# Moving the per-group row-max split from GpSimd to VectorE, with its place in the half-step schedule

A Trainium2 kernel in raw Bass, reviewed for correctness before it was run.

## The reference

~~~python
import numpy as np
import jax
import jax.numpy as jnp
def _softmax(x, axis=-1):
    return jax.nn.softmax(x, axis=axis)
def _gelu(x):
    return jax.nn.gelu(x, approximate=True)
def _silu(x):
    return jax.nn.silu(x)
def _sigmoid(x):
    return jax.nn.sigmoid(x)
def _layernorm(x, axis=-1, eps=1e-05):
    m = jnp.mean(x, axis=axis, keepdims=True)
    v = jnp.var(x, axis=axis, keepdims=True)
    return (x - m) / jnp.sqrt(v + eps)
def _scatter_add(tgt, idx, src, axis=0):
    return tgt.at[idx].add(src)
def _segment_sum(src, seg, n):
    return jax.ops.segment_sum(src, seg, n)
kernel_name = 'mk_seq_postln_d2_jaxref_r8_7caa44'
def setup_inputs(seed: int=0):
    np.random.seed(seed)
    _w = jnp.asarray
    def _L0_attn_setup():
        import jax, jax.numpy as jnp
        import numpy as np
        EMBED_DIM = 128
        NUM_HEADS = 16
        HEAD_DIM = EMBED_DIM // NUM_HEADS
        ROPE_BASE = 10000.0
        def rotate_half(x):
            d = x.shape[-1] // 2
            x1, x2 = (x[..., :d], x[..., d:])
            return jnp.concatenate((-x2, x1), axis=-1)
        key = jax.random.key(seed)
        k_x, k_wqkv, k_bqkv, k_wo, k_bo = jax.random.split(key, 5)
        C = EMBED_DIM
        x = jax.random.normal(k_x, (4, 256, C), dtype=jnp.float32)
        s = 1.0 / np.sqrt(C)
        W_qkv = jax.random.uniform(k_wqkv, (C, 3 * C), minval=-s, maxval=s, dtype=jnp.float32)
        b_qkv = jax.random.uniform(k_bqkv, (3 * C,), minval=-s, maxval=s, dtype=jnp.float32)
        W_out = jax.random.uniform(k_wo, (C, C), minval=-s, maxval=s, dtype=jnp.float32)
        b_out = jax.random.uniform(k_bo, (C,), minval=-s, maxval=s, dtype=jnp.float32)
        return {'x': x, 'W_qkv': W_qkv, 'b_qkv': b_qkv, 'W_out': W_out, 'b_out': b_out}
    _L0_attn_in = _L0_attn_setup()
    def _L0_ffn_setup():
        import jax, jax.numpy as jnp
        import numpy as np
        B, S, H = (2, 128, 128)
        E, F = (16, 64)
        G, TOPK_G, TOPK = (4, 2, 4)
        N_SHARED = 2
        ROUTE_SCALE = 1.0
        FS = N_SHARED * F
        def _gate(x, w_gate):
            T = x.shape[0]
            scores = jax.nn.sigmoid(x @ w_gate.T)
            sv = scores.reshape(T, G, E // G)
            group_scores = jax.lax.top_k(sv, 2)[0].sum(-1)
            top_groups = jax.lax.top_k(group_scores, TOPK_G)[1]
            allowed = jnp.zeros((T, G), dtype=bool).at[jnp.arange(T)[:, None], top_groups].set(True)
            masked = jnp.where(allowed[:, :, None], sv, -jnp.inf).reshape(T, E)
            _, idx = jax.lax.top_k(masked, TOPK)
            w = jnp.take_along_axis(scores, idx, axis=1)
            w = w / (w.sum(-1, keepdims=True) + 1e-06) * ROUTE_SCALE
            return (w, idx)
        def _swiglu(x, w1, w3, w2):
            return jax.nn.silu(x @ w1.T) * (x @ w3.T) @ w2.T
        key = jax.random.key(seed)
        ks = jax.random.split(key, 8)
        scale = 0.02
        return {'hidden_states': jax.random.normal(ks[0], (B, S, H), dtype=jnp.float32), 'w_gate': jax.random.normal(ks[1], (E, H), dtype=jnp.float32) * scale, 'w1_e': jax.random.normal(ks[2], (E, F, H), dtype=jnp.float32) * scale, 'w3_e': jax.random.normal(ks[3], (E, F, H), dtype=jnp.float32) * scale, 'w2_e': jax.random.normal(ks[4], (E, H, F), dtype=jnp.float32) * scale, 'w1_s': jax.random.normal(ks[5], (FS, H), dtype=jnp.float32) * scale, 'w3_s': jax.random.normal(ks[6], (FS, H), dtype=jnp.float32) * scale, 'w2_s': jax.random.normal(ks[7], (H, FS), dtype=jnp.float32) * scale}
    _L0_ffn_in = _L0_ffn_setup()
    def _L1_attn_setup():
        import jax, jax.numpy as jnp
        import numpy as np
        INV_SQRT_M = 1.0 / np.sqrt(256.0).astype(np.float32)
        def _kernel_features(x, random_matrix):
            x_proj = jnp.einsum('bhsd,dm->bhsm', x, random_matrix)
            return (jax.nn.elu(x_proj) + 1.0) * INV_SQRT_M
        key = jax.random.key(seed)
        ks = jax.random.split(key, 7)
        B, S, D, H, M = (4, 512, 128, 16, 32)
        hd = D // H
        std = 1.0 / np.sqrt(D)
        return {'x': jax.random.normal(ks[0], (B, S, D), jnp.float32), 'Wq': jax.random.normal(ks[1], (D, D), jnp.float32) * std, 'bq': jnp.zeros((D,), jnp.float32), 'Wk': jax.random.normal(ks[2], (D, D), jnp.float32) * std, 'bk': jnp.zeros((D,), jnp.float32), 'Wv': jax.random.normal(ks[3], (D, D), jnp.float32) * std, 'bv': jnp.zeros((D,), jnp.float32), 'Wo': jax.random.normal(ks[4], (D, D), jnp.float32) * std, 'bo': jnp.zeros((D,), jnp.float32), 'random_matrix': jax.random.normal(ks[5], (hd, M), jnp.float32)}
    _L1_attn_in = _L1_attn_setup()
    def _L1_ffn_setup():
        import jax, jax.numpy as jnp
        import numpy as np
        TOP_K = 2
        EPS = 1e-06
        key = jax.random.key(seed)
        ks = jax.random.split(key, 6)
        B_, T, D = (8, 256, 128)
        E, R_ = (8, 16)
        scale = 1.0 / np.sqrt(D)
        x = jax.random.normal(ks[0], (B_, T, D), dtype=jnp.float32)
        W = jax.random.normal(ks[1], (D, D), dtype=jnp.float32) * scale
        b = jax.random.normal(ks[2], (D,), dtype=jnp.float32)
        R = jax.random.normal(ks[3], (E, D), dtype=jnp.float32) * scale
        A = jax.random.normal(ks[4], (E, R_, D), dtype=jnp.float32) * scale
        B = jax.random.normal(ks[5], (D, R_), dtype=jnp.float32)[None] * jnp.ones((E, 1, 1), jnp.float32)
        B = jax.random.normal(ks[5], (E, D, R_), dtype=jnp.float32) * (1.0 / np.sqrt(R_))
        return {'x': x, 'W': W, 'b': b, 'R': R, 'A': A, 'B': B}
    _L1_ffn_in = _L1_ffn_setup()
    _d = {'L0_attn_x': _L0_attn_in['x'], 'L0_attn_W_qkv': _L0_attn_in['W_qkv'], 'L0_attn_b_qkv': _L0_attn_in['b_qkv'], 'L0_attn_W_out': _L0_attn_in['W_out'], 'L0_attn_b_out': _L0_attn_in['b_out'], 'L0_ffn_w_gate': _L0_ffn_in['w_gate'], 'L0_ffn_w1_e': _L0_ffn_in['w1_e'], 'L0_ffn_w3_e': _L0_ffn_in['w3_e'], 'L0_ffn_w2_e': _L0_ffn_in['w2_e'], 'L0_ffn_w1_s': _L0_ffn_in['w1_s'], 'L0_ffn_w3_s': _L0_ffn_in['w3_s'], 'L0_ffn_w2_s': _L0_ffn_in['w2_s'], 'L1_attn_Wq': _L1_attn_in['Wq'], 'L1_attn_bq': _L1_attn_in['bq'], 'L1_attn_Wk': _L1_attn_in['Wk'], 'L1_attn_bk': _L1_attn_in['bk'], 'L1_attn_Wv': _L1_attn_in['Wv'], 'L1_attn_bv': _L1_attn_in['bv'], 'L1_attn_Wo': _L1_attn_in['Wo'], 'L1_attn_bo': _L1_attn_in['bo'], 'L1_attn_random_matrix': _L1_attn_in['random_matrix'], 'L1_ffn_W': _L1_ffn_in['W'], 'L1_ffn_b': _L1_ffn_in['b'], 'L1_ffn_R': _L1_ffn_in['R'], 'L1_ffn_A': _L1_ffn_in['A'], 'L1_ffn_B': _L1_ffn_in['B']}
    _x0 = _d['L0_attn_x']
    _d['L0_attn_x'] = jax.random.normal(jax.random.fold_in(jax.random.key(seed), 1), (4, 512, 128), dtype=_x0.dtype)
    del _x0
    return _d
def reference(L0_attn_x, L0_attn_W_qkv, L0_attn_b_qkv, L0_attn_W_out, L0_attn_b_out, L0_ffn_w_gate, L0_ffn_w1_e, L0_ffn_w3_e, L0_ffn_w2_e, L0_ffn_w1_s, L0_ffn_w3_s, L0_ffn_w2_s, L1_attn_Wq, L1_attn_bq, L1_attn_Wk, L1_attn_bk, L1_attn_Wv, L1_attn_bv, L1_attn_Wo, L1_attn_bo, L1_attn_random_matrix, L1_ffn_W, L1_ffn_b, L1_ffn_R, L1_ffn_A, L1_ffn_B):
    def _L0_attn_ref(x, W_qkv, b_qkv, W_out, b_out):
        import jax, jax.numpy as jnp
        import numpy as np
        EMBED_DIM = 128
        NUM_HEADS = 16
        HEAD_DIM = EMBED_DIM // NUM_HEADS
        ROPE_BASE = 10000.0
        def rotate_half(x):
            d = x.shape[-1] // 2
            x1, x2 = (x[..., :d], x[..., d:])
            return jnp.concatenate((-x2, x1), axis=-1)
        B, T, C = x.shape
        H, Dh = (NUM_HEADS, HEAD_DIM)
        qkv = (x @ W_qkv + b_qkv).reshape(B, T, 3, H, Dh).transpose(2, 0, 3, 1, 4)
        q, k, v = (qkv[0], qkv[1], qkv[2])
        inv_freq = 1.0 / ROPE_BASE ** (jnp.arange(0, Dh, 2, dtype=jnp.float32) / Dh)
        freqs = jnp.arange(T, dtype=jnp.float32)[:, None] * inv_freq[None, :]
        emb = jnp.concatenate((freqs, freqs), axis=-1)
        cos, sin = (jnp.cos(emb), jnp.sin(emb))
        q = q * cos + rotate_half(q) * sin
        k = k * cos + rotate_half(k) * sin
        scale = 1.0 / np.sqrt(Dh)
        attn = jax.nn.softmax(jnp.einsum('bhqd,bhkd->bhqk', q, k) * scale, axis=-1)
        out = jnp.einsum('bhqk,bhkd->bhqd', attn, v)
        out = out.transpose(0, 2, 1, 3).reshape(B, T, C)
        return out @ W_out + b_out
    def _L0_ffn_ref(hidden_states, w_gate, w1_e, w3_e, w2_e, w1_s, w3_s, w2_s):
        import jax, jax.numpy as jnp
        import numpy as np
        B, S, H = (2, 128, 128)
        E, F = (16, 64)
        G, TOPK_G, TOPK = (4, 2, 4)
        N_SHARED = 2
        ROUTE_SCALE = 1.0
        FS = N_SHARED * F
        def _gate(x, w_gate):
            T = x.shape[0]
            scores = jax.nn.sigmoid(x @ w_gate.T)
            sv = scores.reshape(T, G, E // G)
            group_scores = jax.lax.top_k(sv, 2)[0].sum(-1)
            top_groups = jax.lax.top_k(group_scores, TOPK_G)[1]
            allowed = jnp.zeros((T, G), dtype=bool).at[jnp.arange(T)[:, None], top_groups].set(True)
            masked = jnp.where(allowed[:, :, None], sv, -jnp.inf).reshape(T, E)
            _, idx = jax.lax.top_k(masked, TOPK)
            w = jnp.take_along_axis(scores, idx, axis=1)
            w = w / (w.sum(-1, keepdims=True) + 1e-06) * ROUTE_SCALE
            return (w, idx)
        def _swiglu(x, w1, w3, w2):
            return jax.nn.silu(x @ w1.T) * (x @ w3.T) @ w2.T
        shape = hidden_states.shape
        x = hidden_states.reshape(-1, H)
        weights, idx = _gate(x, w_gate)
        combine = (jax.nn.one_hot(idx, E, dtype=x.dtype) * weights[..., None]).sum(1)
        g = jax.nn.silu(jnp.einsum('th,efh->tef', x, w1_e))
        u = jnp.einsum('th,efh->tef', x, w3_e)
        routed = jnp.einsum('tef,ehf,te->th', g * u, w2_e, combine)
        shared = _swiglu(x, w1_s, w3_s, w2_s)
        return (routed + shared).reshape(shape)
    def _L1_attn_ref(x, Wq, bq, Wk, bk, Wv, bv, Wo, bo, random_matrix):
        import jax, jax.numpy as jnp
        import numpy as np
        INV_SQRT_M = 1.0 / np.sqrt(256.0).astype(np.float32)
        def _kernel_features(x, random_matrix):
            x_proj = jnp.einsum('bhsd,dm->bhsm', x, random_matrix)
            return (jax.nn.elu(x_proj) + 1.0) * INV_SQRT_M
        B, S, D = x.shape
        hd, M = random_matrix.shape
        H = D // hd
        q = (x @ Wq + bq).reshape(B, S, H, hd).transpose(0, 2, 1, 3)
        k = (x @ Wk + bk).reshape(B, S, H, hd).transpose(0, 2, 1, 3)
        v = (x @ Wv + bv).reshape(B, S, H, hd).transpose(0, 2, 1, 3)
        q_prime = _kernel_features(q, random_matrix)
        k_prime = _kernel_features(k, random_matrix)
        kv = jnp.einsum('bhsm,bhsd->bhmd', k_prime, v)
        k_sum = k_prime.sum(axis=2)
        out = jnp.einsum('bhsm,bhmd->bhsd', q_prime, kv)
        normalizer = jnp.einsum('bhsm,bhm->bhs', q_prime, k_sum)[..., None]
        normalizer = jnp.maximum(normalizer, 1e-06)
        out = out / normalizer
        out = out.transpose(0, 2, 1, 3).reshape(B, S, D)
        return out @ Wo + bo
    def _L1_ffn_ref(x, W, b, R, A, B):
        import jax, jax.numpy as jnp
        import numpy as np
        TOP_K = 2
        EPS = 1e-06
        base_out = jnp.einsum('btd,od->bto', x, W) + b
        logits = jnp.einsum('btd,ed->bte', x, R)
        gate = jax.nn.softmax(logits, axis=-1)
        E = gate.shape[-1]
        _, idx = jax.lax.top_k(gate, TOP_K)
        mask = jax.nn.one_hot(idx, E, dtype=gate.dtype).sum(axis=-2)
        gate = gate * mask
        gate = gate / (gate.sum(axis=-1, keepdims=True) + EPS)
        h = jnp.einsum('btd,erd->bter', x, A)
        gh = gate[..., None] * h
        lora_out = jnp.einsum('bter,eor->bto', gh, B)
        return base_out + lora_out
    x = L0_attn_x
    x = _layernorm(x + _L0_attn_ref(x, L0_attn_W_qkv, L0_attn_b_qkv, L0_attn_W_out, L0_attn_b_out), axis=-1)
    x = _layernorm(x + _L0_ffn_ref(x, L0_ffn_w_gate, L0_ffn_w1_e, L0_ffn_w3_e, L0_ffn_w2_e, L0_ffn_w1_s, L0_ffn_w3_s, L0_ffn_w2_s), axis=-1)
    x = _layernorm(x + _L1_attn_ref(x, L1_attn_Wq, L1_attn_bq, L1_attn_Wk, L1_attn_bk, L1_attn_Wv, L1_attn_bv, L1_attn_Wo, L1_attn_bo, L1_attn_random_matrix), axis=-1)
    x = _layernorm(x + _L1_ffn_ref(x, L1_ffn_W, L1_ffn_b, L1_ffn_R, L1_ffn_A, L1_ffn_B), axis=-1)
    return x
_drawn_inputs = setup_inputs
def setup_inputs(seed=0):
    import zlib
    import numpy as np
    out = dict(_drawn_inputs(seed))
    spreads = {'L1_attn_bq': (0.0, 0.371),
     'L1_attn_bk': (0.0, 0.648),
     'L1_attn_bv': (0.0, 0.1),
     'L1_attn_bo': (0.0, 0.1)}
    factors = {'L0_ffn_w_gate': 3.929,
     'L0_ffn_w1_e': 5.153,
     'L0_ffn_w3_e': 4.19,
     'L0_ffn_w2_e': 3.74,
     'L0_ffn_w3_s': 3.48,
     'L0_ffn_w2_s': 2.922}
    for name, (base, spread) in spreads.items():
        noise = np.random.default_rng([zlib.crc32(name.encode()), seed]).standard_normal(out[name].shape)
        drawn = base * np.exp(spread * noise) if base else spread * noise
        out[name] = jnp.asarray(drawn.astype(out[name].dtype))
    for name, factor in factors.items():
        out[name] = (out[name] * factor).astype(out[name].dtype)
    return out
~~~

## The kernel before

This version passed the check below.

Parts that the change does not touch are left out, as marked.

~~~python
from contextlib import ExitStack
import numpy as np
import concourse.bass as bass
from concourse import mybir
P = 128
F32 = mybir.dt.float32
BF16 = mybir.dt.bfloat16
ALU = mybir.AluOpType
ACT = mybir.ActivationFunctionType
X = mybir.AxisListType.X
NB, T, D = 4, 512, 128
NT = T // P
H, DH = 16, 8
HG = 4
NG = H // HG
GROUPS = NB * NG
KROW = 96
AHEAD = 2 * HG * NT + 4
E0, F0, EP = 16, 64, 8
E1, R1 = 8, 16
M1 = 32
HW = HG * DH
KVW = HW + 1
LN_EPS = 1e-5
TWO_ONES = float(np.array([0x3F803F80], np.uint32).view(np.float32)[0])
EARLY = dict(w_kq=4 * D, b_rope=4, cos=T, sin=T, w_v=D, ident=P, bv_row=D)
LATE = dict(w_out=D, bout_row=D, wg=E0, w1=E0 * F0, w3=E0 * F0, w2=EP * D, w1s=D, w3s=D, w2s=D, reset16=NT * E0,
# ... lines 28 to 35 left out
EARLY_AT, EARLY_N = columns(EARLY)
LATE_AT, LATE_N = columns(LATE)
def program(nc, x_in, xT_in, early_in, late_in, sel_in, identb_in, stack_dram, out):
    with ExitStack() as ctx:
        def sb(name, shape, dt=F32):
            return ctx.enter_context(nc.sbuf_tensor(name, shape, dt))
        def sem(name):
            return ctx.enter_context(nc.semaphore(name))
# ... lines 44 to 55 left out
        QS = [sb(f"QS{i}", [P, H, T], BF16) for i in range(2)]
        KS = [sb(f"KS{i}", [P, H, T], BF16) for i in range(2)]
        VA = [sb(f"VA{i}", [P, NT, H, 32]) for i in range(2)]
        probs = sb("probs", [P, 2, HG, T])
        OU = sb("OU", [P, 2, NG, T])
        negmax = sb("negmax", [P, 4, HG * NT])
        maxrem = sb("maxrem", [P, 2, HG * NT])
        maxq = sb("maxq", [P, 2, 3, HG * NT], BF16)
        maxp = sb("maxp", [3 * HG * NT, 2, P], BF16)
        rden = sb("rden", [P, NT, H])
# ... lines 66 to 77 left out
        VK = sb("VK", [P, NT, NG, KVW])
        KVB = sb("KVB", [P, 2, NG, HW])
# ... lines 80 to 88 left out
        QF = A1.rearrange("p (i c t) -> p i c t", i=2, c=NT)
        KF = B1[:, 0:4 * T].rearrange("p (n f) -> p n f", n=NT)
# ... lines 91 to 97 left out
        psum = ctx.enter_context(nc.psum_tensor("psum", [P, 8, 512], F32))
        ps = [psum[:, i, :] for i in range(8)]
        x_ld, res_ld, rope_ld, table_ld, early_ld, late_ld, init_pool, init_dve = (
            sem(n) for n in ("x_ld", "res_ld", "rope_ld", "table_ld", "early_ld", "late_ld", "init_pool", "init_dve"))
        sm_full, sm_free, s_full, exp_done, pv_done, o_evac = (
            sem(n) for n in ("sm_full", "sm_free", "s_full", "exp_done", "pv_done", "o_evac"))
        ps_full = [sem(f"ps_full{i}") for i in range(8)]
        rot0_done, rot_done, v_done, maxq_done, maxp_done, identb_ld = (
            sem(n) for n in ("rot0_done", "rot_done", "v_done", "maxq_done", "maxp_done", "identb_ld"))
        split_done = [sem(f"split_done{i}") for i in range(2)]
        parts_st = [sem(f"parts_st{i}") for i in range(2)]
        qk_ld = [sem(f"qk_ld{i}") for i in range(2)]
        qk_first = sem("qk_first")
        maxrow_ld = [sem(f"maxrow_ld{i}") for i in range(2)]
        attn_done, attnT_done, resT_done, x2T_done, x3T_done = (
            sem(n) for n in ("attn_done", "attnT_done", "resT_done", "x2T_done", "x3T_done"))
        sum_done = [sem(f"sum_done{k}") for k in range(4)]
        stat_done = [sem(f"stat_done{k}") for k in range(4)]
        rstd_done = [sem(f"rstd_done{k}") for k in range(4)]
        res_done = [sem(f"res_done{k}") for k in range(4)]
        expneg_done, cparts_done, cT_done = (sem(n) for n in ("expneg_done", "cparts_done", "cT_done"))
        tanh_done, gated_done, prod_done, hid_done, down_done = (
            sem(n) for n in ("tanh_done", "gated_done", "prod_done", "hid_done", "down_done"))
        dve_chain, pool_chain = (sem(n) for n in ("dve_chain", "pool_chain"))
        wr_done, row_done, kb_done, ks_ld, expq_done, qf_done, expk_done, kf_done, vk_done, kvb_done = (
            sem(n) for n in ("wr_done", "row_done", "kb_done", "ks_ld", "expq_done", "qf_done", "expk_done",
                             "kf_done", "vk_done", "kvb_done"))
        sums_done = [sem(f"sums_done{i}") for i in range(2)]
        floor_done, lh_done, lsub_done, lexp_done, gh_done, ghT_done, stored = (
            sem(n) for n in ("floor_done", "lh_done", "lsub_done", "lexp_done", "gh_done", "ghT_done", "stored"))
        bias_done = [sem(f"bias_done{k}") for k in range(4)]
        MISC = 7
        HALVES = GROUPS * NT * 2
        PAIRS = EP + 1
        last = NB - 1
        ropes = [("rope", b, m) for b in range(2) for m in range(4)]
        slots = [[] for _ in range(HALVES)]
        for b in range(NB):
            w = 32 * b
            for g in range(4):
                if 4 * b + g + 1 < GROUPS:
                    slots[max(0, w + 8 * g - 2)].append(("maxq", 4 * b + g + 1, 0))
                    slots[w + 8 * g].append(("max", 4 * b + g + 1, 0))
            if b + 1 < NB:
                slots[w + 2].append(("stacks", b + 1, 0))
                slots[w + 13].append(("val", b + 1, 0))
            if b + 2 < NB:
                for m, at in enumerate((7, 10, 17, 19)):
                    slots[w + at].append(("rope", b + 2, m))
                slots[w + 16].append(("split", b + 2, 0))
                slots[w + 24].append(("split", b + 2, 1))
                slots[w + 20].append(("store", b + 2, 0))
                slots[w + 28].append(("store", b + 2, 1))
            if b:
                for i, at in enumerate((1, 3, 5, 9)):
                    slots[w + at].append(("heads", b - 1, i))
                for kind, at in (("attnT", 12), ("proj", 15), ("norm", 24), ("resT", 26)):
                    slots[w + at].append((kind, b - 1, 0))
        slots[8].append(("late", 0, 0))
        for at, kind, b in ((1, "gate", 0), (16, "combine", 0), (17, "gate", 1), (31, "combine", 1)):
            slots[32 * last + at].append((kind, b, 0))
        beside = [[] for _ in range(NB * PAIRS + 12)]
        for at, kind, b, i in ((0, "gate", 2, 0), (0, "heads", 3, 0), (1, "heads", 3, 1), (2, "heads", 3, 2), (3, "heads", 3, 3),
                               (4, "attnT", 3, 0), (5, "wR", 0, 0), (5, "proj", 3, 0), (6, "wR", 0, 1), (7, "kb", 0, 0),
                               (7, "norm", 3, 0), (8, "combine", 2, 0), (8, "kb", 0, 1), (9, "resT", 3, 0),
                               (13, "gate", 3, 0), (20, "combine", 3, 0)):
            beside[at].append((kind, b, i))
        a_round = (("K", 0, 0), ("AT", 1, 0), ("K", 0, 1), ("Y1", 1, 0), ("K", 0, 2), ("ghT", 2, 0), ("K", 0, 3),
                   ("V", 0, 0), ("norm2", 1, 0), ("Y2", 2, 0), ("Q", 0, 0), ("Q", 0, 1), ("x3T", 1, 0), ("Q", 0, 2),
                   ("norm3", 2, 0), ("lg", 1, 0), ("Q", 0, 3), ("KV", 0, 0), ("O", 0, 1), ("O", 0, 0), ("OT", 0, 1),
                   ("OT", 0, 0))
        round_at = (4, 4, 5, 5, 5, 6, 6, 7, 7, 7, 8, 8, 9, 9, 9, 10, 10, 11, 12, 12, 12, 12)
        for n in range(NB):
            w = PAIRS * (n + 1)
            for at, kind in ((0, "chunk"), (1, "norm1"), (3, "x2T")):
                beside[w + at].append((kind, n, 0))
            if n + 1 < NB:
                for (kind, back, c), at in zip(a_round, round_at):
                    if n >= back:
                        beside[w + at].append((kind, n - back, c))
        layer2 = [s for one in beside[NB * PAIRS:] for s in one]
        del beside[NB * PAIRS:]
# ... lines 180 to 182 left out
        uses = [[] for _ in range(8)]
        in_misc = ("rope", "val", "max", "heads", "attnT", "proj", "resT", "gate", "combine", "wR", "kb", "x2T")
        uses[MISC] = [s for one in [[("val", 0, 0), ("max", 0, 0)]] + slots for s in one if s[0] in in_misc]
        for s in ropes:
            uses[s[2]].append(s)
        for i in range(NB * PAIRS):
            uses[i % 2].append(("gate_e", i, 0))
            uses[2 + i % 2].append(("up_e", i, 0))
            if i % PAIRS < EP:
                uses[4].append(("comb_e", i, 0))
        for b in range(NB):
            uses[5].append(("y_e", b, 0))
        bank_for = {"K": 2, "Q": 0, "V": 4, "KV": 5, "O": 5, "OT": 5, "AT": 7, "Y1": 4, "x3T": 7, "lg": 5, "ghT": 7, "Y2": 6, "x2T": 7}
        swap = 0
        for one in beside + [layer2]:
            for kind, b, c in one:
# ... lines 199 to 205 left out
                else:
                    bank = bank_for[kind] + (c % 2 if kind in ("K", "Q", "O", "OT") else 0)
                uses[bank].append((kind, b, c))
                if kind == "lg":
                    uses[7].append(("lh", b, 0))
        turn = {u: (bank, n) for bank in range(8) for n, u in enumerate(uses[bank])}
        def read_out(u):
# ... lines 213 to 216 left out
            return {"rope": (rot_done, 4 * (b - 1) + c + 1) if b else (rot0_done, c + 1), "val": (v_done, b + 1),
                    "max": (maxp_done, b + 1),
                    "heads": (attn_done, NT * b + c + 1), "attnT": (attnT_done, b + 1), "proj": (sum_done[0], b + 1),
                    "resT": (resT_done, b + 1), "gate": (expneg_done, b + 1), "combine": (cT_done, b + 1),
# ... lines 221 to 248 left out
        def _(sp):
# ... lines 250 to 281 left out
            for w in range(HALVES):
                for kind, a, m in slots[w]:
                    if kind == "max":
                        load_max(a)
                    if kind == "store":
# ... lines 287 to 289 left out
                sp.dma_start(bias_stack[i:i + 1, :, :], bias_parts[0:1, :, i, :]).then_inc(ks_ld, 16)
            for b in range(NB):
                sp.wait_ge(res_done[3], b + 1)
                sp.dma_start(out[b * T:(b + 1) * T, :].rearrange("(n p) d -> p n d", p=P),
                             outb[:, b * NT:(b + 1) * NT, :]).then_inc(stored, 16)
            sp.wait_ge(stored, 16 * NB)
        @block.gpsimd
        def _(pool):
            n = [0]
            def link(ins):
                n[0] += 1
                ins.then_inc(pool_chain, 1)
                pool.wait_ge(pool_chain, n[0])
            def tt(o, a, b, op):
                return nc.gpsimd.tensor_tensor(out=o, in0=a, in1=b, op=op)
            def rope_split(b, i):
                v = rot[:, 2 * i, :]
                pool.wait_ge(rot_done, 4 * (b - 1) + 2 * i + 2)
                pool.wait_ge(parts_st[i], 48 * b)
                link(tt(v, v, c_["cos"], ALU.mult))
                link(tt(rot[:, 2 * i + 1, :], rot[:, 2 * i + 1, :], c_["sin"], ALU.mult))
                link(tt(v, v, rot[:, 2 * i + 1, :], ALU.add))
                nc.gpsimd.tensor_scalar(parts[:, i, 0, :], v, 1.0, None, ALU.mult).then_inc(split_done[i], 1)
            def rest_split(b, i):
                v = rot[:, 2 * i, :]
                pool.wait_ge(split_done[i], 3 * b + 1)
                link(tt(v, v, parts[:, i, 0, :], ALU.subtract))
                nc.gpsimd.tensor_scalar(parts[:, i, 1, :], v, 1.0, None, ALU.mult).then_inc(split_done[i], 1)
                pool.wait_ge(split_done[i], 3 * b + 2)
                tt(parts[:, i, 2, :], v, parts[:, i, 1, :], ALU.subtract).then_inc(split_done[i], 1)
            def split_max(G):
                pool.wait_ge(sm_free, HG * NT * (G + 1))
                if G >= 2:
                    wait_full(pool, ("max", G - 2, 0))
                v, r, o = negmax[:, G % 4, :], maxrem[:, G % 2, :], maxq[:, G % 2, :, :]
                link(nc.gpsimd.tensor_scalar(o[:, 0, :], v, 1.0, None, ALU.mult))
                link(tt(r, v, o[:, 0, :], ALU.subtract))
                link(nc.gpsimd.tensor_scalar(o[:, 1, :], r, 1.0, None, ALU.mult))
                tt(o[:, 2, :], r, o[:, 1, :], ALU.subtract).then_inc(maxq_done, 1)
            def deviation(k, b):
                pool.wait_ge(stat_done[k], b + 1)
                link(nc.gpsimd.tensor_scalar(var[:, b, :], mv[:, b, :, 1], LN_EPS, None, ALU.add))
                tt(rstd[:, b, :], var[:, b, :], minus_half[:, :], ALU.pow).then_inc(rstd_done[k], 1)
            def add_row(name, k, b):
                v = res[:, b * NT:(b + 1) * NT, :]
                tt(v, v, c_[name].unsqueeze(1).to_broadcast([P, NT, D]), ALU.add).then_inc(bias_done[k], 1)
            def beside_pool(kind, a, m):
                if kind == "rope" and m % 2 == 1 and a:
                    rope_split(a, m // 2)
                if kind == "split":
                    rest_split(a, m)
                if kind == "maxq":
                    split_max(a)
                if kind == "norm":
                    deviation(0, a)
                if kind == "norm1":
                    deviation(1, a)
                if kind == "norm2":
                    deviation(2, a)
                if kind == "norm3":
                    deviation(3, a)
                if kind == "x2T":
                    pool.wait_ge(x2T_done, a + 1)
                    add_row("bo1_row", 2, a)
                if kind == "x3T":
                    pool.wait_ge(x3T_done, a + 1)
                    add_row("lb_row", 3, a)
            link(nc.gpsimd.memset(minus_half[:, :], -0.5))
            nc.gpsimd.memset(wide(KS[0], 64, KROW), 0.0).then_inc(init_pool, 1)
            pool.wait_ge(init_pool, 1)
            link(nc.gpsimd.memset(wide(QS[1], 64, KROW), 0.0))
            link(nc.gpsimd.memset(wide(KS[1], 64, KROW), 0.0))
            nc.gpsimd.memset(wide(KS[1], KROW, P), TWO_ONES).then_inc(init_pool, 1)
            pool.wait_ge(init_pool, 2)
            pool.wait_ge(table_ld, 16)
            beside_pool("rope", 1, 1)
            beside_pool("split", 1, 0)
            for i in range(2):
                link(nc.gpsimd.memset(VA[i][:, :, :, DH + 1:], 0.0))
                nc.gpsimd.memset(VA[i][:, :, :, DH:DH + 1], 1.0).then_inc(init_pool, 1)
                pool.wait_ge(init_pool, i + 3)
            beside_pool("rope", 1, 3)
            beside_pool("split", 1, 1)
            link(nc.gpsimd.memset(onesb[:, :], 1.0))
            nc.gpsimd.memset(VK[:, :, :, :], 1.0).then_inc(init_pool, 1)
            pool.wait_ge(init_pool, 5)
            for w in range(HALVES):
                for s in slots[w]:
                    beside_pool(*s)
                if w == 7:
                    pool.wait_ge(res_ld, 16)
                    pool.wait_ge(late_ld, 32)
                if w % 32 == 7:
                    add_row("bout_row", 0, w // 32)
# ... lines 384 to 387 left out
        def _(pe):
            mm = nc.tensor.matmul
            tr = nc.tensor.transpose
            def scores_for_max(u):
                G, i = divmod(u, HG * NT)
                b, h, qt = G // NG, HG * (G % NG) + i // NT, i % NT
                if i == 0 and G == 0:
                    pe.wait_ge(qk_first, 32)
                if i == 0 and (G == 1 or G and G % NG == 0):
                    pe.wait_ge(qk_ld[b % 2], 32 * (b // 2 + 1))
                if G == 0 and u >= 6:
                    pe.wait_ge(sm_free, u - 5)
                if G:
                    pe.wait_ge(sm_free, u - 3 if u < HG * NT + 2 else u - 1)
                mm(sm_bank(u)[:, :], QS[b % 2][0:KROW, h, qt * P:(qt + 1) * P], KS[b % 2][0:KROW, h, :],
                   start=True, stop=True).then_inc(sm_full, 1)
            def scores(w):
# ... lines 405 to 407 left out
                if w == 0:
                    pe.wait_ge(init_dve, 3)
                    pe.wait_ge(sm_free, HG * NT)
                if kt == 0 and hf == 0:
                    pe.wait_ge(maxrow_ld[G % 2], 16 * (G // 2 + 1))
                if w >= 2:
# ... lines 414 to 442 left out
            def beside_pe(kind, b, m):
# ... lines 444 to 497 left out
                if kind == "max":
                    pe.wait_ge(maxq_done, b + 1)
                    if b == 0:
                        pe.wait_ge(identb_ld, 16)
# ... lines 502 to 619 left out
            pe.wait_ge(exp_done, HALVES)
            pe.wait_ge(sm_free, GROUPS * HG * NT)
            for i in range(NB * PAIRS):
                b, p = divmod(i, PAIRS)
# ... lines 624 to 764 left out
        def _(dve):
            V = nc.vector
            n = [0]
            def link(ins):
                n[0] += 1
                ins.then_inc(dve_chain, 1)
# ... lines 771 to 842 left out
            def route(a):
                dve.wait_ge(expneg_done, a + 1)
                s = r3(1, E0)
                yield from after(V.tensor_scalar(rt[:, 0, :], rt[:, 0, :], 1.0, None, ALU.add))
                yield from after(V.reciprocal(rt[:, 1, :], rt[:, 0, :]))
                sg = rt[:, 1, :].rearrange("p (g e) -> p g e", e=4)
# ... lines 849 to 854 left out
                yield from after(V.tensor_reduce(out=gs[:, :, 0:4], in_=pr.rearrange("p (t g) e -> p t g e", g=4), axis=X,
                                                 op=ALU.max))
                m8 = r3(5, 8)
                for t in range(NT):
                    ins = V.max(m8[:, t, :], gs[:, t, :])
                yield from after(ins)
                yield from top(rt, gs, m8, 2, 8, 6, "reset8")
                allow = r3(6, 8)[:, :, 0:4]
                am1 = r3(11, 4)
                V.tensor_scalar(am1, allow, -1.0, None, ALU.add)
                mk = rt[:, 12, :].rearrange("p (t g e) -> p t g e", g=4, e=4)
                s44 = rt[:, 1, :].rearrange("p (t g e) -> p t g e", g=4, e=4)
                yield from after(tt(mk, s44, allow.unsqueeze(3).to_broadcast([P, NT, 4, 4]), ALU.mult))
                yield from after(tt(mk, mk, am1.unsqueeze(3).to_broadcast([P, NT, 4, 4]), ALU.add))
                masked = r3(12, E0)
                for t in range(NT):
                    ins = V.max(m8[:, t, :], masked[:, t, :])
                yield from after(ins)
                yield from top(rt, masked, m8, 4, E0, 13, "reset16")
                w = r3(18, E0)
                yield from after(tt(w, s, r3(13, E0), ALU.mult))
                tot = rt[:, 19, 0:NT]
                yield from after(V.reduce_sum(tot, w, X))
                yield from after(V.tensor_scalar(tot, tot, 1e-6, None, ALU.add))
                yield from after(V.reciprocal(tot, tot))
                yield from after(tt(w, w, tot.unsqueeze(2).to_broadcast([P, NT, E0]), ALU.mult))
                if a:
                    wait_full(dve, ("combine", a - 1, 0))
                yield from after(V.tensor_copy(cparts[:, :, 0:E0], w))
                yield from after(tt(w, w, cparts[:, :, 0:E0], ALU.subtract))
                yield from after(V.tensor_copy(cparts[:, :, E0:2 * E0], w))
                tt(cparts[:, :, 2 * E0:], w, cparts[:, :, E0:2 * E0], ALU.subtract).then_inc(cparts_done, 1)
                yield
            def lora_gates(b):
# ... lines 889 to 892 left out
                yield from after(V.reciprocal(tot, tot))
                yield from after(tt(gate8[:, :, :], e, tot.unsqueeze(2).to_broadcast([P, NT, E1]), ALU.mult))
                m8 = r3(5, 8, rl)
                for t in range(NT):
                    ins = V.max(m8[:, t, :], gate8[:, t, :])
                yield from after(ins)
                yield from top(rl, gate8[:, :, :], m8, 2, E1, 6, "reset8")
                yield from after(tt(gate8[:, :, :], gate8[:, :, :], r3(6, E1, rl), ALU.mult))
                yield from after(V.reduce_sum(tot, gate8[:, :, :], X))
                yield from after(V.tensor_scalar(tot, tot, 1e-6, None, ALU.add))
                yield from after(V.reciprocal(tot, tot))
                yield from after(tt(gate8[:, :, :], gate8[:, :, :], tot.unsqueeze(2).to_broadcast([P, NT, E1]), ALU.mult))
                dve.wait_ge(lh_done, b + 1)
                v = gh.rearrange("p n (e r) -> p n e r", r=R1)
                tt(v, v, gate8[:, :, :].unsqueeze(3).to_broadcast([P, NT, E1, R1]), ALU.mult).then_inc(gh_done, 1)
                yield
            def reduce_scores(u):
                G, i = divmod(u, HG * NT)
                dve.wait_ge(sm_full, u + 1)
                if i == 0 and G >= 4:
                    dve.wait_ge(maxq_done, G - 3)
                V.tensor_reduce(out=negmax[:, G % 4, i:i + 1], in_=sm_bank(u)[:, :], axis=X, op=ALU.max,
                                negate=True).then_inc(sm_free, 1)
            def split_max(G):
                dve.wait_ge(sm_free, HG * NT * (G + 1))
                if G >= 2:
                    wait_full(dve, ("max", G - 2, 0))
                v, r, o = negmax[:, G % 4, :], maxrem[:, G % 2, :], maxq[:, G % 2, :, :]
                yield from after(V.tensor_copy(o[:, 0, :], v))
                yield from after(tt(r, v, o[:, 0, :], ALU.subtract))
                yield from after(V.tensor_copy(o[:, 1, :], r))
                tt(o[:, 2, :], r, o[:, 1, :], ALU.subtract).then_inc(maxq_done, 1)
                yield
            def beside_dve(kind, a, m):
                u = (kind, a, m)
                if kind == "maxq" and a == 0:
                    urgent.insert(0, split_max(a))
                if kind == "rope" and a == 0:
                    wait_full(dve, u)
                    if m == 0:
                        dve.wait_ge(table_ld, 16)
                    V.scalar_tensor_tensor(out=rot[:, m, :], in0=bank_of(u)[:, :], scalar=c_["b_rope"][:, m:m + 1],
                                           in1=c_["cos"] if m % 2 == 0 else c_["sin"],
                                           op0=ALU.add, op1=ALU.mult).then_inc(rot0_done, 1)
                    if m % 2:
                        dve.wait_ge(rot0_done, m + 1)
                        i = m // 2
                        v = rot[:, m - 1, :]
                        link(tt(v, v, rot[:, m, :], ALU.add))
                        V.tensor_copy(parts[:, i, 0, :], v).then_inc(split_done[i], 1)
                        dve.wait_ge(split_done[i], 1)
                        link(tt(v, v, parts[:, i, 0, :], ALU.subtract))
                        V.tensor_copy(parts[:, i, 1, :], v).then_inc(split_done[i], 1)
                        dve.wait_ge(split_done[i], 2)
                        tt(parts[:, i, 2, :], v, parts[:, i, 1, :], ALU.subtract).then_inc(split_done[i], 1)
                if kind == "val":
                    wait_full(dve, u)
                    if a >= 2:
                        dve.wait_ge(pv_done, NG * NT * (a - 1))
                    tt(VA[a % 2][:, :, :, 0:DH], bank_of(u)[:, :].rearrange("p (t h d) -> p t h d", t=NT, d=DH),
                       c_["bv_row"].rearrange("p (h d) -> p h d", d=DH).unsqueeze(1).to_broadcast([P, NT, H, DH]),
                       ALU.add).then_inc(v_done, 1)
                if kind == "heads":
                    wait_full(dve, u)
                    if a >= 2 and m == 0:
                        wait_full(dve, ("attnT", a - 2, 0))
                    v = bank_of(u)[:, :].rearrange("p (h c) -> p h c", c=32)
                    link(V.reciprocal(rden[:, m, :], v[:, :, DH]))
                    tt(attn[:, a % 2, m, :].rearrange("p (h d) -> p h d", d=DH), v[:, :, 0:DH],
                       rden[:, m, :].unsqueeze(2).to_broadcast([P, H, DH]), ALU.mult).then_inc(attn_done, 1)
                if kind in ("proj", "Y1", "Y2"):
                    wait_full(dve, u)
                    k = {"proj": 0, "Y1": 2, "Y2": 3}[kind]
                    add_residual(k, a, bank_of(u)[:, :])
                    urgent.append(statistics(k, a))
                if kind == "chunk":
                    dve.wait_ge(down_done, (a + 1) * PAIRS)
                    add_residual(1, a, bank_of(("y_e", a, 0))[:, :])
                    urgent.append(statistics(1, a))
                if kind in ("norm", "norm1", "norm2", "norm3", "resT", "x2T", "x3T", "combine", "ghT"):
                    finish(kind in ("combine", "ghT"))
                if kind[:4] == "norm":
                    urgent.append(normalise(int(kind[4:] or 0), a))
                if kind == "gate":
                    routing.append(route(a))
                if kind == "kb":
                    wait_full(dve, u)
                    if m:
                        dve.wait_ge(kb_done, m)
                    V.tensor_scalar(bias_row[:, :], bank_of(u)[:, :], 1.0, None, ALU.add).then_inc(row_done, 1)
                    dve.wait_ge(row_done, m + 1)
                    v, o = bias_row[0:1, :], bias_parts[0:1, m, :, :]
                    link(V.tensor_copy(o[:, 0, :], v))
                    link(tt(v, v, o[:, 0, :], ALU.subtract))
                    link(V.tensor_copy(o[:, 1, :], v))
                    tt(o[:, 2, :], v, o[:, 1, :], ALU.subtract).then_inc(kb_done, 1)
                if kind == "K":
                    i = 4 * a + m
                    dve.wait_ge(expk_done, i + 1)
                    if a and m == 0:
                        wait_full(dve, ("KV", a - 1, 0))
                    V.scalar_tensor_tensor(out=KF[:, m, :], in0=ek_[:, i % 2, :], scalar=1.0, in1=bank_of(u)[:, :],
                                           op0=ALU.min, op1=ALU.max).then_inc(kf_done, 1)
                    step(3)
                if kind == "V":
# ... lines 998 to 1004 left out
                if kind == "Q":
                    i = 4 * a + m
                    dve.wait_ge(expq_done, i + 1)
                    if a >= 2 and m == 0:
                        wait_full(dve, ("O", a - 2, 0))
                    V.scalar_tensor_tensor(out=QF[:, a % 2, m, :], in0=eq_[:, i % 2, :], scalar=1.0, in1=bank_of(u)[:, :],
                                           op0=ALU.min, op1=ALU.max).then_inc(qf_done, 1)
                    step(3)
                if kind == "KV":
# ... lines 1014 to 1017 left out
                    own = c_["mask"].unsqueeze(1).to_broadcast([P, NG, HW])
                    tt(KVB[:, 1, :, :], own, kv[:, :, HW:KVW].to_broadcast([P, NG, HW]), ALU.mult)
                    tt(KVB[:, 0, :, :], kv[:, :, 0:HW], own, ALU.mult).then_inc(kvb_done, 1)
                    step(8)
                if kind == "OT" and m == 1:
                    wait_full(dve, u)
                    V.tensor_scalar(rt[:, 20, :], bank_of(u)[:, 0:NT * H], 256e-6, None, ALU.max).then_inc(floor_done, 1)
                    step(1)
                    dve.wait_ge(floor_done, a + 1)
                    link(V.reciprocal(rt[:, 21, :], rt[:, 20, :]))
                if kind == "OT" and m == 0:
                    wait_full(dve, u)
                    if a >= 2:
                        wait_full(dve, ("AT", a - 2, 0))
                    tt(attn[:, a % 2, :, :].rearrange("p t (h d) -> p t h d", d=DH),
                       bank_of(u)[:, :].rearrange("p (t h d) -> p t h d", t=NT, d=DH),
                       rt[:, 21, :].rearrange("p (t h) -> p t h", h=H).unsqueeze(3).to_broadcast([P, NT, H, DH]),
                       ALU.mult).then_inc(attn_done, 1)
                    step(8)
                if kind == "lg":
                    wait_full(dve, u)
                    lg = bank_of(u)[:, 0:NT * E1].rearrange("p (t e) -> p t e", e=E1)
                    mx = rl[:, 2, 0:NT]
                    link(V.tensor_reduce(out=mx, in_=lg, axis=X, op=ALU.max))
                    tt(r3(0, E1, rl), lg, mx.unsqueeze(2).to_broadcast([P, NT, E1]), ALU.subtract).then_inc(lsub_done, 1)
                    routing.append(lora_gates(a))
            V.memset(minus1[:, :], -1.0).then_inc(init_dve, 1)
            V.memset(wide(QS[0], 64, KROW), 0.0).then_inc(init_dve, 1)
            for s in ropes[:4]:
                beside_dve(*s)
            dve.wait_ge(early_ld, 16)
            beside_dve("val", 0, 0)
            V.memset(wide(KS[0], KROW, P), TWO_ONES).then_inc(init_dve, 1)
            for u in range(AHEAD):
                reduce_scores(u)
                if u == HG * NT:
                    beside_dve("maxq", 0, 0)
                    finish()
            for w in range(HALVES):
                for i in range(2):
                    if AHEAD + 2 * w + i < GROUPS * HG * NT:
                        reduce_scores(AHEAD + 2 * w + i)
                    step(2)
                for s in slots[w]:
                    beside_dve(*s)
            for i in range(NB * PAIRS):
                b, p = divmod(i, PAIRS)
                g, u = ("gate_e", i, 0), ("up_e", i, 0)
                dve.wait_ge(tanh_done, i + 1)
                h_ = gate_s[:, i % 2, :]
                V.scalar_tensor_tensor(out=h_, in0=h_, scalar=1.0, in1=bank_of(g)[:, :], op0=ALU.add, op1=ALU.mult)\
                    .then_inc(gated_done, 1)
                step(1)
                wait_full(dve, u)
                dve.wait_ge(gated_done, i + 1)
                if i >= 3:
                    dve.wait_ge(down_done, i - 2)
                if p == EP:
                    V.scalar_tensor_tensor(out=hid[:, i % 3, :], in0=h_, scalar=0.5, in1=bank_of(u)[:, :],
                                           op0=ALU.mult, op1=ALU.mult).then_inc(hid_done, 1)
                else:
                    tt(prod[:, i % 2, :], h_, bank_of(u)[:, :], ALU.mult).then_inc(prod_done, 1)
                    step(2)
                    dve.wait_ge(prod_done, b * EP + p + 1)
                    c = ("comb_e", i, 0)
                    wait_full(dve, c)
                    tt(hid[:, i % 3, :], prod[:, i % 2, :], bank_of(c)[:, :], ALU.mult).then_inc(hid_done, 1)
                step(3)
                for s in beside[i]:
# ... lines 1087 to 1090 left out
def rows(v):
    return np.broadcast_to(np.asarray(v)[None, :], (P, v.shape[0]))
def kernel(**inputs):
    import concourse.bacc as bacc
# ... lines 1095 to 1105 left out
    inv = (1.0 / np.float32(10000.0) ** (np.arange(0, DH, 2, dtype=np.float32) / np.float32(DH))).astype(np.float32)
    ang = (np.arange(T, dtype=np.float32)[None, :] * inv[d % (DH // 2)][:, None]).astype(np.float64)
    sign = np.where(d < DH // 2, -1.0, 1.0)[:, None]
    early = dict(w_kq=np.concatenate([wk[:, order], wk[:, partner], wq[:, order], wq[:, partner]], 1), w_v=wv,
                 b_rope=np.stack([b_k[order], b_k[partner], b_q[order], b_q[partner]], 1),
# ... lines 1111 to 1124 left out
    late = dict(w_out=a["L0_attn_W_out"], bout_row=rows(a["L0_attn_b_out"]), wg=a["L0_ffn_w_gate"].T,
                w1=a["L0_ffn_w1_e"].reshape(E0 * F0, D).T, w3=a["L0_ffn_w3_e"].reshape(E0 * F0, D).T, w2=w2,
                w1s=a["L0_ffn_w1_s"].T, w3s=a["L0_ffn_w3_s"].T, w2s=a["L0_ffn_w2_s"].T, reset16=reset(E0),
                wqT=a["L1_attn_Wq"].T, wkT=a["L1_attn_Wk"].T, wv1=a["L1_attn_Wv"], wo1=a["L1_attn_Wo"], rbd=rbd,
                bq_rep=np.broadcast_to(a["L1_attn_bq"][:, None], (D, P)), bk_rep=np.broadcast_to(a["L1_attn_bk"][:, None], (D, P)),
                bv1_row=rows(a["L1_attn_bv"]), bo1_row=rows(a["L1_attn_bo"]), mask=mask,
                lr=a["L1_ffn_R"].T, la=a["L1_ffn_A"].reshape(E1 * R1, D).T, lw=a["L1_ffn_W"].T,
# ... lines 1132 to 1143 left out
    args = [nc.dram_tensor(k, v.shape, mybir.dt.from_np(v.dtype), kind="ExternalInput").ap() for k, v in arrays.items()]
    stack_dram = nc.dram_tensor("stack_dram", (NB, 2, 9 * DH, H, T), BF16, kind="Internal").ap()
    out = nc.dram_tensor("out_y", (NB * T, D), F32, kind="ExternalOutput").ap()
# ... lines 1147 to 1150 left out
~~~

## The change

The change takes the three-way bf16 split of each group's negated row maxima away from GpSimd and runs it on VectorE, the engine that already produces those maxima. The VectorE generator that served group 0 now serves all sixteen groups and goes to the front of the urgent queue, so it is issued between score reductions. Group 0's split starts as soon as its sixteenth reduction is issued. Group 1's transpose moves to half-step 2 so that VectorE has a half-step in which to produce its input.

~~~diff
--- before.py
+++ after.py
@@ -136,9 +136,9 @@
             w = 32 * b
             for g in range(4):
                 if 4 * b + g + 1 < GROUPS:
                     slots[max(0, w + 8 * g - 2)].append(("maxq", 4 * b + g + 1, 0))
-                    slots[w + 8 * g].append(("max", 4 * b + g + 1, 0))
+                    slots[max(2, w + 8 * g)].append(("max", 4 * b + g + 1, 0))
             if b + 1 < NB:
                 slots[w + 2].append(("stacks", b + 1, 0))
                 slots[w + 13].append(("val", b + 1, 0))
             if b + 2 < NB:
@@ -316,17 +316,8 @@
                 link(tt(v, v, parts[:, i, 0, :], ALU.subtract))
                 nc.gpsimd.tensor_scalar(parts[:, i, 1, :], v, 1.0, None, ALU.mult).then_inc(split_done[i], 1)
                 pool.wait_ge(split_done[i], 3 * b + 2)
                 tt(parts[:, i, 2, :], v, parts[:, i, 1, :], ALU.subtract).then_inc(split_done[i], 1)
-            def split_max(G):
-                pool.wait_ge(sm_free, HG * NT * (G + 1))
-                if G >= 2:
-                    wait_full(pool, ("max", G - 2, 0))
-                v, r, o = negmax[:, G % 4, :], maxrem[:, G % 2, :], maxq[:, G % 2, :, :]
-                link(nc.gpsimd.tensor_scalar(o[:, 0, :], v, 1.0, None, ALU.mult))
-                link(tt(r, v, o[:, 0, :], ALU.subtract))
-                link(nc.gpsimd.tensor_scalar(o[:, 1, :], r, 1.0, None, ALU.mult))
-                tt(o[:, 2, :], r, o[:, 1, :], ALU.subtract).then_inc(maxq_done, 1)
             def deviation(k, b):
                 pool.wait_ge(stat_done[k], b + 1)
                 link(nc.gpsimd.tensor_scalar(var[:, b, :], mv[:, b, :, 1], LN_EPS, None, ALU.add))
                 tt(rstd[:, b, :], var[:, b, :], minus_half[:, :], ALU.pow).then_inc(rstd_done[k], 1)
@@ -337,10 +328,8 @@
                 if kind == "rope" and m % 2 == 1 and a:
                     rope_split(a, m // 2)
                 if kind == "split":
                     rest_split(a, m)
-                if kind == "maxq":
-                    split_max(a)
                 if kind == "norm":
                     deviation(0, a)
                 if kind == "norm1":
                     deviation(1, a)
@@ -924,9 +913,9 @@
                 tt(o[:, 2, :], r, o[:, 1, :], ALU.subtract).then_inc(maxq_done, 1)
                 yield
             def beside_dve(kind, a, m):
                 u = (kind, a, m)
-                if kind == "maxq" and a == 0:
+                if kind == "maxq":
                     urgent.insert(0, split_max(a))
                 if kind == "rope" and a == 0:
                     wait_full(dve, u)
                     if m == 0:
@@ -1049,9 +1038,9 @@
             beside_dve("val", 0, 0)
             V.memset(wide(KS[0], KROW, P), TWO_ONES).then_inc(init_dve, 1)
             for u in range(AHEAD):
                 reduce_scores(u)
-                if u == HG * NT:
+                if u == HG * NT - 1:
                     beside_dve("maxq", 0, 0)
                     finish()
             for w in range(HALVES):
                 for i in range(2):
~~~

## The check

The check is the build for the chip, then a run in the instruction-level simulator with its race detector on. The run must end, and the outputs must be finite and agree with the reference within bounds. The ways it can end:

A. it passes
B. a data race: two accesses to the same memory (SBUF, PSUM or DRAM) that nothing orders, a PSUM bank conflict among them
C. a semaphore race: a wait that different increments can meet, or an increment or clear that is not ordered with a wait and can change what the wait sees
D. deadlock or hang: instructions wait on each other for ever, whether the build finds the cycle, the simulator stops, or the run times out
E. NaN or inf turns up in an output or on the way
F. wrong values: finite, but they differ from the reference by more than the check allows
G. a read of memory that was never written or still holds another tile's data, or an access out of bounds
H. the build refuses the kernel: no space, an operand or instruction that the hardware rules do not allow, or a check of the builder such as low-precision accumulation
I. the chip stops the program with an error

## The review, before the run

The constants are HG·NT = 16, GROUPS = 16, HALVES = 128 and AHEAD = 36. At the end of half-step w, VectorE has issued reductions up to u = 37 + 2w.

**Own-engine wait on `sm_free`.** `dve.wait_ge(sm_free, HG * NT * (G + 1))` now waits on increments from the same queue, so those reductions must come earlier in program order.
- Group G ≥ 2 is queued at w = 8(G−1)−2, when u has reached 16G + 17; it needs 16G + 15.
- G = 1 is queued at w = 0 with u = 37; it needs 31.
- G = 0 runs after u = 15, which is exactly sixteen increments, so `HG * NT - 1` is the earliest legal place.
- G = 15 is queued at w = 110, after all 256 reductions.

**Deadlock between PE and VectorE.** This place deserves the least trust. PE's "max" stops on `pe.wait_ge(maxq_done, b + 1)`, and VectorE must reach that increment without needing later PE work.
- The generator has three `after` yields and a last instruction, so four advances issue `maxq_done`.
- Each half-step gives two `step(2)` calls, and `urgent.insert(0, ...)` gives the split priority.
- Queued at slot 8k−2, it completes during w = 8k−1; PE waits at slot 8k.
- For G = 1 it is queued at slot 0, runs in w = 1 after reductions 38 and 39, and PE waits at slot 2.
- Left at slot 0, PE could have stopped before issuing scores 38 and 39. `max(2, ...)` closes that cycle.
- Even if `step` were slower, the next `finish()` drains the queue. The body of `step` is not shown, so some doubt stays.

**`maxq` and `maxrem` reuse (two slots).** `wait_full(dve, ("max", G - 2, 0))` orders the new writes after PE's transpose of G−2. That transpose waited on the previous `maxq_done`, which also covers the last read of `maxrem`. The G−2 transpose sits many half-steps earlier, so this wait cannot close a cycle.

**`negmax` reuse (four slots).** `dve.wait_ge(maxq_done, G - 3)` protects it. Reductions for G begin near w = 8G−18, and the split of G−4 ran near w = 8G−41.

**Order within the split.** Each dependent pair is separated by an `after` wait on `dve_chain`. Other generators and `link` calls may interleave, but all increments come from one in-order engine.

**Semaphore counts.** `maxq_done` formerly had two producers and now has one, sixteen increments in order. The waits of 1 to 16 on PE match.

**Bank 7 turns.** Group 1's "max" moves from slot 0 to slot 2. No other bank-7 user lies in slots 0 to 2, so the order val 0, max 0, max 1 stays. In slot 2, "max" 1 still precedes "stacks" 1, because "max" is appended first. Group 1's row is first needed by `scores(8)`.

**GpSimd without the split.** It can run further ahead. Its remaining work has explicit waits, among them `rot_done`, `parts_st`, `split_done`, `stat_done`, `x2T_done`, `res_ld`, `late_ld`.
- One indirect ordering disappears: PE's wait on GpSimd's `maxq_done` also ordered PE after the `VA`, `onesb` and `VK` memsets.
- The memsets of 1.0 to `VA[0]`, `VA[1]` and `VK` increment `init_pool` and are individually waited at 3, 4 and 5, which suggests consumers wait on exact counts. The PE lines are not visible.
- `VA[1]` is also covered through `split_done[1]`, the store, and `qk_ld[1]`.
- `VK` and `onesb` are used after `rstd_done` chains. `VA[0]` rests on an unseen wait.

**Operands and numerics.** Group 0 already used the same VectorE instructions, with fp32 in, bf16 parts out, and all operands in SBUF. Copying replaces multiplying by 1.0, so the split parts should agree. No shape or PSUM access changes.

**Delay to other generators.** Four advances per group postpone statistics, normalise and route work. The `finish` calls at "norm", "resT" and "combine" still bound it.

Chances: A 83%, B 6%, C 1%, D 7%, E 0.5%, F 1%, G 0.5%, H 0.5%, I 0.5%.

Forecast: A

## The result

The version passed the check. It also gave the right result on a Trainium2 chip.

## An earlier try

An earlier version of this change deadlocked:

~~~text
DeadlockException: Deadlock detected!
simulate(): machine quiescent with 54 timeline(s) still parked — deadlock:
  core 0 I-220: parked on SemWait { wait: SyncWait { sync_type: semaphore, id: 105, ant_name: Some("late_ld"), wait_mode: sem_ge_imm, wait_value: Some(32), wait_reg: None }, receive_overhead_ns: 35 }
  core 0 I-222: parked on DeviceAcquire { device: Engine { engine: Pool, component: WAIT_STAGE }, role: OTHER, parts: DeviceParts { mask: 65535, mode: 0 } }
  core 0 I-3119: parked on SemWait { wait: SyncWait { sync_type: semaphore, id: 121, ant_name: Some("ps_full7"), wait_mode: sem_ge_imm, wait_value: Some(3), wait_reg: None }, receive_overhead_ns: 8 }
  core 0 I-3121: parked on DeviceAcquire { device: Engine { engine: Activation, component: WAIT_STAGE }, role: OTHER, parts: DeviceParts { mask: 65535, mode: 0 } }
  core 0 I-4055: parked on SemWait { wait: SyncWait { sync_type: semaphore, id: 108, ant_name: Some("sm_full"), wait_mode: sem_ge_imm, wait_value: Some(39), wait_reg: None }, receive_overhead_ns: 7 }
  core 0 I-4057: parked on DeviceAcquire { device: Engine { engine: DVE, component: WAIT_STAGE }, role: OTHER, parts: DeviceParts { mask: 65535, mode: 0 } }
[cut]
~~~

From that version to this one:

~~~diff
--- before.py
+++ after.py
@@ -131,19 +131,19 @@
         PAIRS = EP + 1
         last = NB - 1
         ropes = [("rope", b, m) for b in range(2) for m in range(4)]
         slots = [[] for _ in range(HALVES)]
         for b in range(NB):
             w = 32 * b
             for g in range(4):
                 if 4 * b + g + 1 < GROUPS:
                     slots[max(0, w + 8 * g - 2)].append(("maxq", 4 * b + g + 1, 0))
-                    slots[w + 8 * g].append(("max", 4 * b + g + 1, 0))
+                    slots[max(2, w + 8 * g)].append(("max", 4 * b + g + 1, 0))
             if b + 1 < NB:
                 slots[w + 2].append(("stacks", b + 1, 0))
                 slots[w + 13].append(("val", b + 1, 0))
             if b + 2 < NB:
                 for m, at in enumerate((7, 10, 17, 19)):
                     slots[w + at].append(("rope", b + 2, m))
                 slots[w + 16].append(("split", b + 2, 0))
                 slots[w + 24].append(("split", b + 2, 1))
                 slots[w + 20].append(("store", b + 2, 0))
~~~

## Which parts matter

Each of these was run through the same check:

- the change without its part at lines 140 to 140 (from `slots[w + 8 * g].append(("max", 4 * b + g + 1, 0))`) of the kernel before: deadlocked ("DeadlockException: Deadlock detected! / simulate(): machine quiescent with 54 timeline(s) still parked — deadlock: /   core 0 I-220: parked on SemWait { wait: SyncWait { sync_type: semaphore, id: 105, ant_name: Some("late_ld"), wait_mode: sem_ge_imm, wait_value: Some(32), wait_reg: None }, receive_overhead_ns: 35 }")
- the change without its part at lines 320 to 328 (from `def split_max(G):`) of the kernel before: passed the check

## Why

The risk in this change is a cross-engine cycle. Group 1's split used to sit on GpSimd's own queue. There the split itself waited on another engine only for `sm_free` ≥ 32, which VectorE reaches in its first `AHEAD` = 36 reductions. On VectorE the split shares one queue with `reduce_scores`, and that function waits for PE.

**The earlier try, in code order.** With "max" 1 at slot 0:
- On VectorE, half-step 0 issues reductions 36 and 37, and then `urgent.insert(0, split_max(a))` only queues the split. Half-step 1 starts with `reduce_scores(38)`, whose `dve.wait_ge(sm_full, u + 1)` waits for 39. The first `step(2)` that could advance the split stands after it.
- On PE, `pe.wait_ge(maxq_done, b + 1)` for group 1 belongs to slot 0. The hang is consistent with score 38 standing behind it.
- So VectorE waits for PE's score 38, and PE waits for the split that stands behind VectorE's reduction 38.

The tool text fits. VectorE is parked on `sm_full` at 39. The Activation engine is parked on `ps_full7` at 3. Bank 7's uses begin "val" 0, "max" 0, "max" 1, so the missing third fill is group 1's transpose. GpSimd's stop on `late_ld` is at its half-step 7 and names neither side of the cycle. PE's own parked line is cut and PE's loop is left out, so PE's place is inferred.

**What breaks the cycle.** `slots[max(2, w + 8 * g)]` moves group 1's "max" from slot 0 to slot 2. The earlier try differs from this version in that line alone, and the run with that part left out deadlocked in the same way. The line is therefore necessary. On the same reading of PE's place, VectorE now gets half-steps 1 and 2, each with two `step(2)` calls, before it needs scores beyond PE's wait. Later groups are queued at 8k−2 for a "max" at 8k, which is the same distance. Slot 1 was not run.

**Self-waits on VectorE.** `dve.wait_ge(sm_free, HG * NT * (G + 1))` is now met by VectorE's own earlier reductions.
- Group 0 is placed after u = 15, when exactly 16 increments have been issued. One trip earlier the queue would wait on itself (not run).
- Group 1 is queued when u has reached 37 and needs 31. A later group G up to 14 has reached 16G + 17 and needs 16G + 15; group 15 has reached the last reduction, 255, which is the one it needs.

**Reuse of `negmax`.** `dve.wait_ge(maxq_done, G - 3)` is also a wait on VectorE's own work now. Reductions for group G ≥ 5 begin in half-step 8G−18. The split of G−4 was queued in half-step 8G−42, or in half-step 0 for G = 5, so it is long past. Group 4 relies on group 0's split, which `finish()` drains before the main loop.

**Reuse of `maxq` and `maxrem`.** `wait_full(dve, ("max", G - 2, 0))` holds new writes until PE has transposed the older contents. Inside the split, each dependent pair is separated by `yield from after(...)`, and the last instruction raises `maxq_done` once per group.

**The removed function.** The run that kept GpSimd's `split_max` definition passed. Its call was still removed, so it was unused code.

**What the evidence does not settle.** The bodies of `step`, `finish` and `after` are left out. How many advances of slack remain, and whether the change's move of group 0's split from `u == HG * NT` to `u == HG * NT - 1` matters, was not run.

## On a chip

Each later VectorE operation of the split reads the previous one's result; the Trainium skill's page "VectorE: DVE Perf Modes" states that on trn2 a same-engine read after write with no semaphore between can read stale data. The code puts `after` between the dependent pairs, and this version gave the right result on a Trainium2 chip.

## The review in hindsight

The review was right. The deciding step was "Left at slot 0, PE could have stopped before issuing scores 38 and 39. `max(2, ...)` closes that cycle." The earlier try stopped with VectorE waiting for `sm_full` at 39, which is reduction 38 and fits that cycle; PE's side of it is inferred.

One supporting step does not hold: "Even if `step` were slower, the next `finish()` drains the queue." After the prologue, the printed VectorE code calls `finish` for the "norm" kinds, "resT", "x2T", "x3T", "combine" and "ghT". Reading the `slots` construction, the first of these in the main loop is "norm" 0 at w = 32 + 24 = 56. Groups 1 to 7 have their "max" before that. If one of these splits were late, VectorE would already be held in `reduce_scores` by a score that PE had not issued, and would never reach the `finish`. For these groups the safety rests on the `step(2)` calls between queueing and PE's wait.

The count for `negmax`, "the split of G−4 ran near w = 8G−41", is right for the later groups. For the first ones the split runs in the prologue or in half-step 1, and the conclusion stands.

## What to carry to other kernels

When work moves from one engine's queue to another's, list every wait that stands before it in the new queue, and ask whether the engine that consumes the result must make progress for those waits to be met. Work that is only queued for later issue counts from the place where it is actually issued. Here the version with two half-steps between queueing and the consumer's wait passed, and the version with zero half-steps between them deadlocked. A wait that used to cross engines may become a wait on the same queue, and then its increments must come earlier in program order.
